# A change to a kernel

A Trainium2 kernel in raw Bass. Each change is traced through the code before it is run; then its result is given, and at the end why.

## The inputs

From the reference program:

~~~python
kernel_name = 'mk_gnn_resnorm_d2_gnn_r8_6b7390'
~~~

The reference program's inputs, by name, type and shape:

~~~text
x: float32 [1250, 512]
src: int32 [21250]
dst: int32 [21250]
edge_weight: float32 [21250]
node_vec1: float32 [1250, 1]
L0_gnn_f_w1: float32 [64, 16]
L0_gnn_f_b1: float32 [16]
L0_gnn_f_w2: float32 [16, 16]
L0_gnn_f_b2: float32 [16]
L0_gnn_s1_w: float32 [4, 16, 512]
L0_gnn_s1_b: float32 [4, 512]
L0_gnn_b1_w: float32 [4, 16, 512]
L0_gnn_b1_b: float32 [4, 512]
L0_gnn_wq: float32 [4, 512, 512]
L0_gnn_bq: float32 [4, 512]
L0_gnn_wk: float32 [4, 512, 512]
L0_gnn_bk: float32 [4, 512]
L0_gnn_wv: float32 [4, 512, 512]
L0_gnn_bv: float32 [4, 512]
L0_gnn_wo: float32 [4, 512, 512]
L0_gnn_bo: float32 [4, 512]
L0_gnn_s2_w: float32 [4, 16, 512]
L0_gnn_s2_b: float32 [4, 512]
L0_gnn_b2_w: float32 [4, 16, 512]
L0_gnn_b2_b: float32 [4, 512]
L0_gnn_m_w1: float32 [4, 512, 512]
L0_gnn_m_b1: float32 [4, 512]
L0_gnn_m_w2: float32 [4, 512, 512]
L0_gnn_m_b2: float32 [4, 512]
L1_gnn_weight: float32 [512, 512]
~~~

## The kernel

This version passes the check below. Parts that the changes do not touch are left out, as marked.

~~~python
# ... lines 1 to 4 stand in the diff
ALU = mybir.AluOpType
ACT = mybir.ActivationFunctionType
AX = mybir.AxisListType
F32 = mybir.dt.float32
F32R = mybir.dt.float32r
BF16 = mybir.dt.bfloat16
F16 = mybir.dt.float16
I32 = mybir.dt.int32
P = 128
N = 1250
NT = -(-N // P)
NP = NT * P
LAST = N - (NT - 1) * P
D = 512
KT = D // P
H = 4
DH = D // H
LAYERS = 4
# ... lines 23 to 25 left out
SCALE = float(DH) ** -0.5
ABSENT = -1e30
E = 21250
GK = 3
GE = GK * P
NG = -(-E // GE)
# ... lines 32 to 45 left out
AHEAD_PIECES = KT + 2
S1, S2, B1, B2, BV = range(5)
KINDS, CKINDS = 5, 4
BIAS_ROWS = 3 * LAYERS * KT
BIG = 3.0e38
# ... lines 51 to 69 stand in the diff
ACT_GROUPS = tuple(j for j in range(8) if j != DVE_GROUP)
TWO_PI = 6.283185307179586
TURN = (6.28125, 2029.0 / 2 ** 20, TWO_PI - 6.28125 - 2029.0 / 2 ** 20)
# ... lines 73 to 83 left out
LBUFS = 4
assert H * NT % LBUFS == 0
QKO = KT
MLP1 = QKO + 3 * H
MLP2 = MLP1 + KT
JOBS_AT = {1: ("v0",), 2: ("v1",), 3: ("v2",), 4: ("qk0",), 5: ("qk1",), 6: ("v3",), 7: ("v4",), 8: ("qk2", "v5"),
           9: ("qk3", "v6", "qk4", "v7")}
# ... lines 91 to 94 left out
PER = dict(
# ... lines 96 to 99 left out
    scores_ready=H * NT, masked=H * NT, exped=H * NT, recip_ready=H * NT,
# ... lines 101 to 105 left out
    piece_hi=4 * H + 2 * KT, piece_split=4 * H + 2 * KT, pads_zero=3,
    bias_cur=1,
)
def build(nc, T, out):
    ctx = ExitStack()
    with ctx:
        def sb(name, shape, dt, c=ctx):
            return c.enter_context(nc.sbuf_tensor(name, shape, dt))
        def sem(name):
            return ctx.enter_context(nc.semaphore(name))
        w_dram = nc.dram_tensor("w_table", [NT, P, N], F32).ap()
        l_dram = nc.dram_tensor("l_table", [NT, P, N], F32).ap()
# ... lines 118 to 122 left out
        bias_all = sb("bias_all", [P, 3, LAYERS, KT], F32)
# ... lines 124 to 142 left out
        with ExitStack() as prep:
            row_raw = sb("row_raw", [KINDS + CKINDS * C16, LAYERS * D], F32, prep)
            row_part = [sb("row_part0", [KINDS + CKINDS * C16, LAYERS * D], BF16, prep)]
# ... lines 146 to 150 left out
        with ExitStack() as prep:
# ... lines 152 to 155 left out
            hcond = sb("hcond", [C16, NP], F32, prep)
        x = sb("x", [P, NT, D], F32)
        with ExitStack() as fin:
# ... lines 159 to 165 stand in the diff
            mw_lo = [sb("mw1_lo", [P, KT, D], F32R, mlp)]
        with ExitStack() as fin:
            res = sb("res", [P, 2, D], F32, fin)
            lw_hi = sb("lw_hi", [P, KT, D], F32R, fin)
            lw_lo = sb("lw_lo", [P, KT, D], F32R, fin)
        q_hi = sb("q_hi", [P, NP], F32R)
        q_lo = sb("q_lo", [P, NP], F32R)
        k_hi = sb("k_hi", [P, NP], F32R)
        k_lo = sb("k_lo", [P, NP], F32R)
# ... lines 175 to 180 left out
        rest_of_counts = sb("rest_of_counts", [P, GAP], F32)
        yT = sb("yT", [P, NT, 2, KT, P], F32R)
        with ExitStack() as prep:
            rest_of_weights = sb("rest_of_weights", [P, V_HEAD], F32, prep)
            with ExitStack() as load:
                iota_i = sb("iota_i", [P, NP], I32, load)
# ... lines 187 to 190 left out
            with ExitStack() as full:
                oh_src = sb("oh_src", [P, P], BF16, full)
                oh_dst = sb("oh_dst", [P, 4, N], BF16, full)
            onehot = sb("onehot", [P, SBUFS, GK, NP], BF16, prep)
# ... lines 195 to 216 left out
        with ExitStack() as prep:
            row_part += [sb(f"row_part{i}", [KINDS + CKINDS * C16, LAYERS * D], BF16, prep) for i in (1, 2)]
            bias_rows = sb("bias_rows", [BIAS_ROWS, P], F32, prep)
# ... lines 220 to 226 left out
        with ExitStack() as prep:
# ... lines 228 to 230 left out
            iota_h = sb("iota_h", [P, NP], F16, prep)
            dist = sb("dist", [P, 2, NP], F16, prep)
# ... lines 233 to 235 left out
        prob = sb("prob", [P, 3, NP], F32)
        ps = ctx.enter_context(nc.psum_tensor("ps", [P, 8 * 512], F32))
        def bank(b, lo=0, hi=512):
            return ps[:, b * 512 + lo:b * 512 + hi]
        S = {name: sem(name) for name in PER}
        piece_in = [sem(f"piece_in{i}") for i in range(2)]
        first_in = [sem(f"first_in{i}") for i in range(AHEAD_PIECES)]
        stacks1_in, stacks2_in, bo_in, b2_in = sem("stacks1_in"), sem("stacks2_in"), sem("bo_in"), sem("b2_in")
        noise_in, f_in, bias_in, x_in, src_in, weight_in, dst_in = (
            sem(n) for n in ("noise_in", "f_in", "bias_in", "x_in", "src_in", "weight_in", "dst_in"))
        pre_set, rows_in, rchain, row_parts, stack_out, stack_set, ones_set = (
            sem(n) for n in ("pre_set", "rows_in", "rchain", "row_parts", "stack_out", "stack_set", "ones_set"))
        pchain, dchain, f_set, sin_ready, emb_ready, hraw, hsilu = (
            sem(n) for n in ("pchain", "dchain", "f_set", "sin_ready", "emb_ready", "hraw", "hsilu"))
        cond_raw, cond_hi, cond_parts, cond_turned, cstack_set, iota_set, iota_cast = (
            sem(n) for n in ("cond_raw", "cond_hi", "cond_parts", "cond_turned", "cstack_set", "iota_set", "iota_cast"))
        zero_source, zero_dma, zero_pool, zero_act = (sem(n) for n in ("zero_source", "zero_dma", "zero_pool", "zero_act"))
        src_cast, off_made, dst_cast, edges_turned, bias_turned, bias_copied, eplan = (
            sem(n) for n in ("src_cast", "off_made", "dst_cast", "edges_turned", "bias_turned", "bias_copied", "eplan"))
# ... lines 255 to 265 stand in the diff
        fvar, x0_bn = sem("fvar"), sem("x0_bn")
        pool_passed, dve_passed, act_passed = sem("pool_passed"), sem("dve_passed"), sem("act_passed")
        z_ready, z_hi_done, z_split, pad_zero = (sem(n) for n in ("z_ready", "z_hi_done", "z_split", "pad_zero"))
        wt_in = [sem(f"wt_in{i}") for i in range(3)]
        wt_turned, wt_hi_done, wt_split, agg_ready, agg_added, res_ready = (sem(n) for n in ("wt_turned", "wt_hi_done", "wt_split", "agg_ready", "agg_added", "res_ready"))
        stored = [sem(f"stored{i}") for i in range(2)]
# ... lines 272 to 278 left out
        def wo_bank(h, t):
            return {NT - 4: 2, NT - 3: 3, NT - 2: 4}.get(t, 7) if h == H - 1 else 7
# ... lines 281 to 286 left out
        NCHUNKS = ((0, 512), (512, HALF), (HALF, HALF + 512), (HALF + 512, NP))
# ... lines 288 to 294 left out
        def pieces(h, g, r):
            if h == H - 1 and g == GROUPS - 1:
                return {0: [MLP1], 1: [MLP1 + 1], 3: [MLP1 + 2]}.get(r, [])
            if r == 1 and g == 0:
                return []
            if r == 3 and g == 0:
                return [QKO + 3 * h + 2]
# ... lines 302 to 307 stand in the diff
            raw = piece[:, n % 2, :]
            if n < QKO:
                return raw, wv_hi[:, n, :], wv_lo[:, n, :]
            if n >= MLP1:
                which, t = divmod(n - MLP1, KT)
                return raw, mw_hi[which][:, t, :], mw_lo[which][:, t, :]
            what = (n - QKO) % 3
            if what == 2:
                return raw, wo_hi[:], wo_lo[:]
            return raw.rearrange("p (t n) -> p t n", t=KT), wqk_hi[:, what], wqk_lo[:, what]
# ... lines 318 to 323 left out
        def _(sp):
# ... lines 325 to 328 left out
                sp.dma_start(dst[FULL_G:NG, 0:TAIL_E], src[rows:E].rearrange("(o e) -> o e", o=1)).then_inc(loaded, 16)
            sp.dma_start(dst_i[FULL_G:NG, TAIL_E:GE],
                         T["dst"][E - (GE - TAIL_E):E].rearrange("(o e) -> o e", o=1)).then_inc(dst_in, 16)
# ... lines 332 to 344 stand in the diff
            for s in S.values():
# ... lines 346 to 351 stand in the diff
            for k, name in enumerate(("s1_w", "s2_w", "b1_w", "b2_w")):
                rows = slice(KINDS + k * C16, KINDS + (k + 1) * C16)
                sp.dma_start(row_raw[rows, :].rearrange("j (l d) -> j l d", l=LAYERS),
# ... lines 355 to 359 left out
            for i, (lo, hi) in enumerate(((0, HALF), (HALF, N))):
# ... lines 361 to 381 left out
            def load_b2(l):
                sp.wait_ge(S["bo_added"], START + l * PER["bo_added"] + NT)
                sp.dma_start(bo_rows[:], T["L0_gnn_m_b2"][bass.ds(l, 1), :].broadcast_to([P, D])).then_inc(b2_in, 16)
            def piece_rows(l, n):
                if QKO <= n < MLP1:
                    h, what = divmod(n - QKO, 3)
# ... lines 388 to 391 left out
                name, t = ("L0_gnn_wv", n) if n < QKO else (("L0_gnn_m_w1", n - MLP1) if n < MLP2 else ("L0_gnn_m_w2", n - MLP2))
                return T[name][bass.ds(l, 1), t * P:(t + 1) * P, :].rearrange("o p n -> p (o n)")
            def load_piece(l, n):
                sp.wait_ge(S["piece_split"], START + l * PER["piece_split"] + n - 1)
                dst = piece[:, n % 2, :]
                if QKO <= n < MLP1 and (n - QKO) % 3 < 2:
                    dst = dst.rearrange("p (t n) -> p t n", t=KT)
                sp.dma_start(dst, piece_rows(l, n)).then_inc(piece_in[n % 2], 16)
            sp.wait_ge(zero_dma, 16 * (len(ZERO_BY_DMA) + 2))
# ... lines 401 to 403 left out
            for n in range(AHEAD_PIECES):
                sp.dma_start(first_raw(n), piece_rows(0, n)).then_inc(first_in[n], 16)
# ... lines 406 to 408 left out
            sp.dma_start(x[0:LAST, NT - 1, :], T["x"][(NT - 1) * P:N, :]).then_inc(x_in, 16)
            def store_weights(i):
                lo, hi = W_PARTS[i]
                sp.dma_start(w_dram[lo:hi].rearrange("t p n -> p t n"), CW[:, 1, lo:hi, :]).then_inc(w_stored[i], 16)
            sp.wait_ge(tables_done, 1)
# ... lines 414 to 449 stand in the diff
                        load_piece(l + 1, n)
                    sp.wait_ge(S["b2_added"], START + l * PER["b2_added"] + NT)
                    load_bo(l + 1)
            for l in range(LAYERS):
                layer(l, l < LAYERS - 1)
            sp.wait_ge(S["masked"], START + LAYERS * PER["masked"])
            for i in range(LBUFS):
                sp.wait_ge(l_in[i], 16 * (LAYERS * H * NT // LBUFS + 1))
            sp.dma_start(x0[:, 0:NT - 1, :], T["x"][0:(NT - 1) * P, :].rearrange("(t p) d -> p t d", p=P)).then_inc(x0_in, 16)
            sp.dma_start(x0[0:LAST, NT - 1, :], T["x"][(NT - 1) * P:N, :]).then_inc(x0_in, 16)
            sp.wait_ge(S["o_ready"], START + LAYERS * PER["o_ready"])
            sp.dma_start(lw_raw[:], T["L1_gnn_weight"].rearrange("(t p) d -> p t d", p=P)).then_inc(lw_in, 16)
            sp.wait_ge(pad_zero, 1)
            for j in range(NT):
                if j >= 3:
                    sp.wait_ge(wt_turned, 3 * (j - 2))
                sp.dma_start(prob[:, j % 3, 0:N], w_dram[j]).then_inc(wt_in[j % 3], 16)
# ... lines 467 to 473 left out
        def _(pool):
# ... lines 475 to 477 left out
            pool.iota(iota_i[:], [[1, NP]], base=0, channel_multiplier=0).then_inc(iota_set, 1)
# ... lines 479 to 481 left out
            for half_, t in ZERO_BY_POOL:
                pool.memset(CW[:, half_, t, :], 0.0).then_inc(zero_pool, 1)
# ... lines 484 to 493 left out
            pool.memset(sin_a[:, N - HALF:HALF], 0.0).then_inc(f_set, 1)
# ... lines 495 to 497 left out
            def link(m):
                link_n[0] += 1
                m.then_inc(pchain, 1)
                pool.wait_ge(pchain, link_n[0])
# ... lines 502 to 507 stand in the diff
                link(pool.tensor_tensor(c32[:, 1], c32[:, 0], cparts[:, :, 0, :], ALU.subtract))
                pool.tensor_copy(cparts[:, :, 3, :], c32[:, 1]).then_inc(cond_parts, 1)
                link(pool.tensor_copy(cparts[:, :, 4, :], c32[:, 1]))
                pool.wait_ge(cond_parts, 1)
                link(pool.tensor_tensor(c32[:, 1], c32[:, 1], cparts[:, :, 3, :], ALU.subtract))
# ... lines 513 to 518 left out
            def weigh(c, lo, hi):
                for part in range(3):
# ... lines 521 to 523 left out
                    m = pool.tensor_tensor(o, oh, wp.unsqueeze(3).to_broadcast([P, hi - lo, GK, WIN]), ALU.mult)
# ... lines 525 to 529 left out
            for c in range(NCH):
# ... lines 531 to 535 left out
                for work in between.get(c, ()):
                    work()
            pool.wait_ge(bias_copied, 1)
            def layer(l, ahead):
                def wait(name, n):
                    pool.wait_ge(S[name], START + l * PER[name] + n)
                def settled():
                    pool.sem_inc(pool_passed, 1)
# ... lines 544 to 547 left out
                    pool.tensor_scalar(rs[:, i:i + 1], mv[:, i, 1:2], EPS, None, ALU.add).then_inc(S["var_eps"], 1)
                    wait("var_eps", n + 1)
                    pool.tensor_tensor(rs[:, i:i + 1], rs[:, i:i + 1], half[:], ALU.pow).then_inc(S["rstd_ready"], 1)
# ... lines 551 to 556 stand in the diff
                    pool.tensor_tensor(x[:, t, :], x[:, t, :], bo_rows[:], ALU.add).then_inc(S["bo_added"], 1)
                def add_b2(t):
                    wait("centered", NT + t + 1)
                    pool.tensor_tensor(x[:, t, :], x[:, t, :], bo_rows[:], ALU.add).then_inc(S["b2_added"], 1)
                def h_rest(c, half_):
                    wait("h_relu", 2 * c + half_ + 1)
                    pool.tensor_tensor(hT_lo[:, c % 2, 2 * half_:2 * half_ + 2, :], h32[:, half_],
                                       hT_hi[:, c % 2, 2 * half_:2 * half_ + 2, :].bitcast(F32), ALU.subtract)\
# ... lines 565 to 568 left out
                pool.tensor_copy(bias[:], bias_all[:, :, bass.ds(l, 1), :].rearrange("p k o t -> p k (o t)")).then_inc(S["bias_cur"], 1)
                for t in range(NT - 1 if l else 0, NT):
                    rsqrt(t)
                    if l == 0 and t == EARLY_STATS - 1:
                        pool.wait_ge(tables_done, 1)
# ... lines 574 to 581 stand in the diff
                pool.wait_ge(bo_in, l * 16 + 16)
                for t in range(NT):
                    add_bo(t)
# ... lines 585 to 614 left out
            for l in range(LAYERS):
                layer(l, l < LAYERS - 1)
            pool.wait_ge(S["m2_ready"], START + LAYERS * NT)
            pool.memset(prob[:, :, N:NP], 0.0).then_inc(pad_zero, 1)
# ... lines 619 to 625 left out
        def _(act):
            act.wait_ge(iota_set, 1)
            for t in ZERO_BY_ACT:
                act.activation(CW[:, 0, t, :], nil[:].to_broadcast([P, N]), ACT.Copy).then_inc(zero_act, 1)
                if t == 0:
                    act.wait_ge(iota_set, 3)
                    act.activation(iota_h[:], iota_i[:], ACT.Copy).then_inc(iota_cast, 1)
                    act.wait_ge(src_in, 32)
                    act.activation(ef[:, 0, :], src_i[:], ACT.Copy).then_inc(src_cast, 1)
                    act.wait_ge(dst_in, 48)
                    act.activation(ef[:, 2, :], dst_i[:], ACT.Copy).then_inc(dst_cast, 1)
            act.wait_ge(iota_cast, 1)
            def distance(group, q):
                act.activation(dist[:, q % 2, :], iota_h[:], ACT.Abs, bias=eT[:, 0, GK - 1, group:group + 1], scale=-1.0)\
# ... lines 640 to 647 stand in the diff
                else:
                    act.wait_ge(rchain, i)
                act.activation(row_part[i][:], row_raw[:], ACT.Copy).then_inc(row_parts, 1)
# ... lines 651 to 657 stand in the diff
            def silu(i):
                lo, hi = NCHUNKS[i]
                act.wait_ge(hraw, i + 1)
                act.activation(hcond[:, lo:hi], ps[0:C16, (6 + i % 2) * 512:(6 + i % 2) * 512 + hi - lo], ACT.Silu, bias=f_b1[:, 0:1])\
                   .then_inc(hsilu, 1)
            def cond_copy():
                act.wait_ge(cond_raw, 1)
                raw = bank(7, 0, NT * C16).rearrange("p (t c) -> p t c", c=C16)
                act.activation(c32[:, 0], raw, ACT.Copy).then_inc(cond_hi, 1)
                act.activation(cparts[:, :, 0:3, :], raw.unsqueeze(2).to_broadcast([P, NT, 3, C16]), ACT.Copy).then_inc(cond_hi, 1)
            def cond_stack():
                act.wait_ge(cond_turned, 1)
                for b, lo, hi in ((6, 0, 8 * P), (7, 8 * P, NP)):
                    act.activation(cstack[0:SLOTS * C16, lo:hi], bank(b).bitcast(BF16)[0:SLOTS * C16, 0:hi - lo], ACT.Copy)\
                       .then_inc(cstack_set, 1)
            between = {6: (biases,), 8: (lambda: row_hi(0),), 13: (sines,), 17: (lambda: silu(0), lambda: silu(1)), 21: (lambda: row_hi(1),),
                       23: (lambda: silu(2), lambda: silu(3)), 28: (cond_copy,), 31: (lambda: row_hi(2),), 39: (cond_stack,),
                       **{44 + 2 * n: (lambda n=n: first_hi(n),) for n in range(AHEAD_PIECES)}}
            act.wait_ge(eplan, 2)
            flag = act.value_load(grow_i[0:1, NG:NG + 1], min_val=0, max_val=1)
            for n in range(NG):
                for work in between.get(n, ()):
# ... lines 680 to 682 left out
                with act.If(flag < 1):
# ... lines 684 to 686 left out
                    act.wait_ge(a_onehot, START + q)
                    if n + 1 < NG:
                        distance(n + 1 if (n + 1) % UNROLL_G != DVE_GROUP else n + 2, q + 1)
                    act.wait_ge(a_dist, START + q + 1)
                    act.wait_ge(e_sum, START + n - AHEAD)
                    act.activation(onehot[:, n % SBUFS, GK - 1, :], dist[:, q % 2, :], ACT.Relu, bias=1.0, scale=-1.0)\
                       .then_inc(a_onehot, 1)
            act.wait_ge(tables_done, 1)
# ... lines 695 to 697 left out
            def log_counts(n):
                t = L_ORDER[n]
                act.activation(CW[:, 0, t, :], CW[:, 0, t, :], ACT.Ln, bias=tiny[:], scale=2.0).then_inc(log_made, 1)
            def layer(l, ahead):
                def wait(name, n):
                    act.wait_ge(S[name], START + l * PER[name] + n)
                def y_hi_(n, after=0):
                    t = n % NT
                    wait("y_turned", after * PER["y_turned"] + n + 1)
                    if l == 0 and n < NT and not after:
                        weights_stored(t)
                    act.activation(y_tile(t)[0], bank(5 + n % 2).rearrange("p (k c) -> p k c", k=KT),
                                   ACT.Copy).then_inc(S["y_hi"], 1)
                def qk_hi_(h, c):
                    wait("qk_ready", GROUPS * h + c + 1)
                    if l == 0 and h == 0:
                        for i in QK_STORES.get(c, ()):
                            act.wait_ge(l_stored[i], 16 * L_STORES[i])
# ... lines 716 to 720 left out
                def v_hi_(t):
# ... lines 722 to 724 left out
                    act.activation(v_hi[:, t, :], bank(job_bank(f"v{t}")), ACT.Copy).then_inc(S["v_hi"], 1)
                def exp(i):
                    wait("masked", i + 1)
# ... lines 728 to 737 stand in the diff
                    if h == H - 1 and g == GROUPS - 1:
                        if r < 2:
                            wait("o_part", r + 1)
# ... lines 741 to 745 left out
                    act.activation(o, i, ACT.Copy).then_inc(S["pt_hi"], 1)
                def o_hi_(h, g):
                    wait("o_ready", GROUPS * h + g + 1)
                    wait("wo_ready", NT * h + 2 * g)
                    act.activation(oT_hi[:], bank(7, 0, PAIR), ACT.Copy).then_inc(S["o_hi"], 1)
# ... lines 751 to 762 left out
                def piece_hi(n, after=0):
                    if n < QKO or n >= MLP2:
                        wait("o_ready", H * GROUPS)
                    elif n >= MLP1:
                        wait("masked", H * NT)
                    elif (n - QKO) % 3 < 2:
                        wait("qk_ready", GROUPS * ((n - QKO) // 3 + after * H))
                    else:
# ... lines 771 to 777 stand in the diff
                    else:
                        qk_hi_(0, int(name[2:]))
                wait("m2_ready", 0)
                wait("bias_cur", 1)
                for t in range(1, NT):
                    if t > 1:
                        y_hi_(t)
                    for name in JOBS_AT.get(t, ()):
                        job_hi(name)
                    if l == 0:
                        for n in ACT_L_AT.get(t, ()):
                            log_counts(n)
# ... lines 790 to 793 left out
                for h in range(H):
                    for g in range(GROUPS):
# ... lines 796 to 801 left out
                        for r in range(5):
# ... lines 803 to 809 left out
                            for n in pieces(h, g, r):
                                piece_hi(n)
# ... lines 812 to 817 left out
                piece_hi(MLP2 - 1)
                y_hi_(NT + 1)
                o_hi_(H - 1, GROUPS - 1)
                for n in range(2):
                    piece_hi(MLP2 + n)
                for c in range(GROUPS):
# ... lines 824 to 829 left out
                    if c == 0:
                        for n in range(2, KT):
                            piece_hi(MLP2 + n)
                    elif ahead and c < GROUPS - 1:
                        piece_hi(2 * c - 2, 1)
                        piece_hi(2 * c - 1, 1)
# ... lines 836 to 838 left out
            for n in range(2):
                for i in ((0, 1, 2), (3,))[n]:
                    log_counts(i)
# ... lines 842 to 847 stand in the diff
                act.wait_ge(lw_turned, t + 1)
                act.activation(lw_hi[:, t, :], bank(5 + t % 2), ACT.Copy).then_inc(lw_hi_done, 1)
            for t in range(NT):
                act.wait_ge(x1_turned, t + 1)
                act.activation(y_tile(t)[0], bank(5 + t % 2).rearrange("p (k c) -> p k c", k=KT), ACT.Copy)\
                   .then_inc(x1_hi, 1)
                if t:
                    act.wait_ge(z_ready, t)
                    act.activation(z_hi[:, t - 1, :], bank(3 + (t - 1) % 2), ACT.Copy).then_inc(z_hi_done, 1)
            act.wait_ge(z_ready, NT)
            act.activation(z_hi[:, NT - 1, :], bank(3 + (NT - 1) % 2), ACT.Copy).then_inc(z_hi_done, 1)
            for j in range(NT):
                for r, (lo, hi) in enumerate(WT_ROUNDS):
# ... lines 861 to 864 left out
                    act.activation(WT_hi[:, j % 2, lo:hi, :], bank(5 + n % 2, 0, (hi - lo) * P).rearrange("p (k c) -> p k c", c=P),
                                   ACT.Copy).then_inc(wt_hi_done, 1)
        @block.vector
        def _(dve):
            dve.memset(ef[:, 3, :], 0.0).then_inc(pre_set, 1)
            dve.memset(CW[:, 1, ZERO_SOURCE, :], 0.0).then_inc(zero_source, 1)
# ... lines 871 to 876 left out
            def link(m):
                link_n[0] += 1
                m.then_inc(dchain, 1)
                dve.wait_ge(dchain, link_n[0])
            dve.wait_ge(dst_cast, 1)
            link(dve.tensor_reduce(gcol[:, 0:1], ef[:, 2, :], AX.X, ALU.min))
            link(dve.tensor_scalar(gcol[:, 0:1], gcol[:, 0:1], float(N - WIN), None, ALU.min))
            dve.tensor_scalar(ef[:, 1, :], ef[:, 2, :], gcol[:, 0:1], None, ALU.subtract).then_inc(off_made, 1)
# ... lines 885 to 909 left out
            def window(c, first):
                off = eT[:, 1, :, first].rearrange("p b g -> p g b")
# ... lines 912 to 927 left out
            dve.wait_ge(zero_dma, 16 * (len(ZERO_BY_DMA) + 2))
            def first_stats(t):
                dve.bn_stats(bn[:, t % 2, :], x[:, t, :]).then_inc(S["bn_done"], 1)
                dve.wait_ge(S["bn_done"], START + t + 1)
                dve.bn_aggr(mv[:, t, :], bn[:, t % 2, :]).then_inc(S["stats_ready"], 1)
            def groups(i):
                for j in range(UNROLL_G):
                    dve.wait_ge(e_sum, START + i * UNROLL_G + j + 1)
# ... lines 936 to 944 left out
                    dve.wait_ge(e_count, START + i * UNROLL_G + j)
# ... lines 946 to 974 left out
            def row_rest(i):
                dve.wait_ge(row_parts, i + 1)
                dve.tensor_tensor(row_raw[:], row_raw[:], row_part[i][:], ALU.subtract).then_inc(rchain, 1)
# ... lines 978 to 982 left out
            for i in range(NG // UNROLL_G - 1):
                for work in between.get(i, ()):
# ... lines 985 to 989 left out
            with dve.If(flag < 1):
                groups(NG // UNROLL_G - 1)
                dve.wait_ge(e_chain, START + 3 * NG)
                dve.wait_ge(e_count, START + NG)
            with dve.Else():
                with dve.Fori(0, NT) as s:
                    with dve.Fori(0, NG) as g:
                        for b in range(GK):
                            step = s * NG * GK + g * GK + b
                            dve.wait_ge(g_chain, START + 3 * step)
                            dve.tensor_scalar(oh_src[:], iota_h[:, bass.ds(s * P, P)], eT[:, 0, b, bass.ds(g, 1)],
                                              None, ALU.is_equal)
                            dve.tensor_scalar(oh_dst[:, 0, :], iota_h[:, 0:N], eT[:, 2, b, bass.ds(g, 1)],
                                              None, ALU.is_equal).then_inc(g_chain, 1)
                            dve.wait_ge(g_chain, START + 3 * step + 1)
                            for part in range(3):
                                m = dve.tensor_tensor(oh_dst[:, 1 + part, :], oh_dst[:, 0, :],
                                                      wpart[:, part, bass.ds(g, 1), b].to_broadcast([P, N]), ALU.mult)
                            m.then_inc(g_onehot, 1)
                            dve.wait_ge(g_sum, step + 1)
                            for k in range(2):
                                dst = CW[:, k, bass.ds(s, 1), :].rearrange("p o n -> p (o n)")
# ... lines 1012 to 1023 stand in the diff
                def rows_of(n):
                    if n < NT:
                        return y1[:, n % 3, :], 2 * (n % 2)
                    return y2[:, n % 2, :], 0
                def center(n):
# ... lines 1029 to 1036 left out
                    dve.scalar_tensor_tensor(out=y, in0=x[:, n % NT, :], scalar=mv[:, n, 0:1], in1=bank(b),
                                             op0=ALU.subtract, op1=ALU.mult).then_inc(S["centered"], 1)
                def norm(n):
# ... lines 1040 to 1042 left out
                    dve.scalar_tensor_tensor(out=y, in0=y, scalar=rs[:, n:n + 1], in1=bank(b + 1),
                                             op0=ALU.mult, op1=ALU.add).then_inc(S["y_ready"], 1)
                def y_lo_(n):
                    wait("y_hi", n + 1)
                    dve.tensor_tensor(y_tile(n % NT)[1], bank(5 + n % 2).rearrange("p (k c) -> p k c", k=KT),
                                      y_tile(n % NT)[0].bitcast(F32), ALU.subtract).then_inc(S["y_split"], 1)
                return wait, center, norm, y_lo_
            def layer(l, ahead):
                wait, center, norm, y_lo_ = normed(l)
                def settled():
                    dve.sem_inc(dve_passed, 1)
# ... lines 1054 to 1065 left out
                def qk_lo_(h, c):
                    wait("qk_hi", GROUPS * h + c + 1)
                    b, at = qk_bank(h, c), 0
                    for i, first_col, end in QK_PARTS[c]:
                        cols = slice(first_col, end)
                        m = dve.scalar_tensor_tensor(out=(q_lo, k_lo)[i][:, cols], in0=bank(b, at, at + end - first_col),
                                                     scalar=bias[:, i, h:h + 1], in1=(q_hi, k_hi)[i][:, cols].bitcast(F32),
                                                     op0=ALU.add, op1=ALU.subtract)
                        at += end - first_col
                    m.then_inc(S["qk_split"], 1)
                def v_lo_(t):
                    wait("v_hi", t + 1)
                    dve.tensor_tensor(v_lo[:, t, :], bank(job_bank(f"v{t}")), v_hi[:, t, :].bitcast(F32),
                                      ALU.subtract).then_inc(S["v_split"], 1)
                def mask(i):
                    wait("scores_ready", i + 1)
# ... lines 1082 to 1093 stand in the diff
                    wait("exped", i + 1)
                    dve.reciprocal(rinv[:, r], rsum[:, r]).then_inc(S["inverted"], 1)
                    wait("inverted", i + 1)
                    dve.scalar_tensor_tensor(out=rnorm[:, i % 8:i % 8 + 1], in0=nmax[:, r], scalar=-ABSENT * SCALE * 0.1, in1=rinv[:, r],
                                             op0=ALU.is_lt, op1=ALU.mult).then_inc(S["recip_ready"], 1)
                def pt_lo_(h, g, r):
# ... lines 1100 to 1103 left out
                    dve.tensor_tensor(lo, i, hi.bitcast(F32), ALU.subtract).then_inc(S["pt_split"], 1)
                def o_lo_(h, g):
                    wait("o_hi", GROUPS * h + g + 1)
                    dve.tensor_tensor(oT_lo[:], bank(7, 0, PAIR), oT_hi[:].bitcast(F32), ALU.subtract).then_inc(S["o_split"], 1)
                def add_wo(h, t):
# ... lines 1109 to 1115 left out
                    dve.scalar_tensor_tensor(out=x[:, t, :], in0=bank(wo_bank(h, t)), scalar=rnorm[:, i % 8:i % 8 + 1], in1=x[:, t, :],
                                             op0=ALU.mult, op1=ALU.add).then_inc(S["x_added"], 1)
                def add_mlp(t):
                    wait("m2_ready", t + 1)
# ... lines 1120 to 1125 stand in the diff
                        qk_lo_(0, int(name[2:]))
                wait("bias_cur", 1)
                for t in range(2, NT):
                    for name in JOBS_AT.get(t - 1, ()):
# ... lines 1130 to 1134 left out
                        norm(t + 2)
                    if l == 0:
                        if EARLY_STATS <= t + 3 < NT:
# ... lines 1138 to 1157 stand in the diff
                        i = NT * h + 2 * g + 2
                        if g:
                            recip(i - 2)
# ... lines 1161 to 1165 left out
                        for r in range(5):
# ... lines 1167 to 1178 left out
                            if r in (0, 2) and not (last and not more):
                                if g:
                                    add_wo(h, 2 * g - 2 + r // 2)
                                elif h:
# ... lines 1183 to 1190 stand in the diff
                            stats(NT + 2 * g - 2)
                            stats(NT + 2 * g - 1)
                    if h < H - 1:
# ... lines 1194 to 1233 left out
            def first(l, step):
                wait, center, norm, y_lo_ = normed(l)
                if step < 2:
                    center(step)
# ... lines 1238 to 1243 stand in the diff
                first(0, step)
            for l in range(LAYERS):
                layer(l, l < LAYERS - 1)
# ... lines 1247 to 1258 left out
            def norm_x1(t):
                dve.wait_ge(frstd, t + 1)
                dve.tensor_scalar(x[:, t, :], x[:, t, :], mv[:, t % 4, 0:1], rs[:, t % 4:t % 4 + 1], ALU.subtract, ALU.mult)\
                   .then_inc(x1_ready, 1)
            def z_lo_(t):
                dve.wait_ge(z_hi_done, t + 1)
                dve.tensor_tensor(z_lo[:, t, :], bank(3 + t % 2), z_hi[:, t, :].bitcast(F32), ALU.subtract).then_inc(z_split, 1)
            dve.wait_ge(S["x_mlp"], START + LAYERS * NT)
            dve.wait_ge(x0_in, 32)
            residual(0)
            for t in range(KT):
                dve.wait_ge(lw_hi_done, t + 1)
                dve.tensor_tensor(lw_lo[:, t, :], bank(5 + t % 2), lw_hi[:, t, :].bitcast(F32), ALU.subtract).then_inc(lw_split, 1)
# ... lines 1272 to 1276 left out
            for t in range(NT):
# ... lines 1278 to 1280 left out
                dve.tensor_tensor(y_tile(t)[1], bank(5 + t % 2).rearrange("p (k c) -> p k c", k=KT),
                                  y_tile(t)[0].bitcast(F32), ALU.subtract).then_inc(x1_split, 1)
# ... lines 1283 to 1289 left out
            def result(j):
# ... lines 1291 to 1294 left out
                dve.tensor_scalar(res[:, j % 2, :], x[:, j, :], mv[:, n % 4, 0:1], rs[:, n % 4:n % 4 + 1],
                                  ALU.subtract, ALU.mult).then_inc(res_ready, 1)
# ... lines 1297 to 1302 left out
            for j in range(NT):
                for r, (lo, hi) in enumerate(WT_ROUNDS):
                    n = 3 * j + r
                    dve.wait_ge(wt_hi_done, n + 1)
                    dve.tensor_tensor(WT_lo[:, j % 2, lo:hi, :], bank(5 + n % 2, 0, (hi - lo) * P).rearrange("p (k c) -> p k c", c=P),
                                      WT_hi[:, j % 2, lo:hi, :].bitcast(F32), ALU.subtract).then_inc(wt_split, 1)
# ... lines 1309 to 1314 left out
        def _(pe):
# ... lines 1316 to 1341 left out
            def turn_biases():
                pe.wait_ge(bias_in, 48)
                pe.transpose(bank(7, 0, BIAS_ROWS), bias_rows[:], ident[0:BIAS_ROWS, 0:BIAS_ROWS]).then_inc(bias_turned, 1)
            def hidden_cond(i):
                lo, hi = NCHUNKS[i]
                if i == 0:
                    pe.wait_ge(f_in, 16 * 5)
                    pe.wait_ge(emb_ready, 1)
                    pe.wait_ge(bias_copied, 1)
# ... lines 1351 to 1354 left out
                mm(ps[0:C16, (6 + i % 2) * 512:(6 + i % 2) * 512 + hi - lo], f_w1[rows, :], sin_a[rows, cols], True, True).then_inc(hraw, 1)
# ... lines 1356 to 1372 left out
            for n in range(NG):
                for work in between.get(n, ()):
                    work()
                with pe.If(flag < 1):
# ... lines 1377 to 1382 left out
                    if n % UNROLL_G != DVE_GROUP:
                        pe.wait_ge(a_onehot, START + n - n // UNROLL_G)
                    pe.wait_ge(e_chain, START + 3 * (n - 1))
                    pe.wait_ge(e_count, START + n - 1)
# ... lines 1387 to 1392 left out
            with pe.If(flag < 1):
                pe.wait_ge(e_chain, START + 3 * (NG - 1))
                pe.wait_ge(e_count, START + NG - 1)
            with pe.Else():
                with pe.Fori(0, NT) as s:
                    with pe.Fori(0, NG) as g:
                        for b in range(GK):
                            step = s * NG * GK + g * GK + b
                            pe.wait_ge(g_onehot, step + 1)
                            pe.wait_ge(g_chain, START + 3 * step)
# ... lines 1403 to 1408 left out
                pe.wait_ge(g_chain, START + 3 * NT * ET)
            pe.wait_ge(cstack_set, 2)
            def normed(l):
                def wait(name, n):
                    pe.wait_ge(S[name], START + l * PER[name] + n)
                def cond(n):
# ... lines 1415 to 1421 left out
                    elif n == NT:
                        wait("masked", H * NT)
# ... lines 1424 to 1428 left out
                def turn_y(n):
# ... lines 1430 to 1434 left out
                    if n in (NT, NT + 1):
                        wait("pt_split", PER["pt_split"] - 1 + n - NT)
# ... lines 1437 to 1443 left out
            def layer(l, ahead):
# ... lines 1445 to 1458 left out
                def qk(h, c):
# ... lines 1460 to 1462 left out
                    elif c < 3:
                        wait("masked", NT * h)
                    else:
                        wait("qk_split", GROUPS * h + c - 2)
                    if c == 0:
                        wait("piece_split", QKO + 3 * h + 2)
# ... lines 1469 to 1476 left out
                def values(t):
                    wait("y_split", t + 1)
                    job_bank_free(f"v{t}")
                    if t == 0:
                        wait("piece_split", QKO)
# ... lines 1482 to 1486 left out
                def scores(i, chunks):
                    for b in chunks:
                        if b in (0, 2, 3):
                            wait("masked", i if b == 2 else max(i - 1, 0))
                        lo, hi = max(b * 512, (i % 2) * N), min((b + 1) * 512, (i % 2 + 1) * N)
                        off = (i % 2) * N
# ... lines 1493 to 1527 left out
                def project(h, g, j):
# ... lines 1529 to 1534 left out
                    if g == 0 and j == 0:
                        wait("piece_split", QKO + 3 * h + 3)
                    cols = slice(j * P, (j + 1) * P)
                    mm3(bank(b), oT_hi[:, cols], oT_lo[:, cols], wo_hi[:], wo_lo[:], True, True).then_inc(S["wo_ready"], 1)
                def hidden(c, half_):
# ... lines 1540 to 1546 left out
                    if n == 0:
                        wait("piece_split", MLP2)
# ... lines 1549 to 1554 left out
                def mlp_out(t):
# ... lines 1556 to 1564 left out
                    if t == 0:
                        wait("piece_split", MLP2 + KT)
# ... lines 1567 to 1668 left out
            pe.wait_ge(tables_done, 1)
# ... lines 1670 to 1674 left out
            pe.wait_ge(S["y_split"], START + LAYERS * PER["y_split"])
# ... lines 1676 to 1744 left out
~~~

## The check

Each version is built for the chip and then run in the instruction-level simulator with its race detector on. The run must end, and the outputs must be finite and agree with the reference within bounds. A version can fail by a data race, a semaphore race, a deadlock, NaN or inf, wrong values, a read of memory that it has not written, or a refusal by the build. The simulator fills memory that was never written with NaN and refuses most reads of bytes that still belong to an earlier tile. The race detector takes semaphore waits and drains, with what follows from them, as order. Queue order serves between TensorE's matmuls and transposes, except in the row-tile case below; on another engine it does not order a compute instruction's write after an earlier compute instruction's read, whatever the distance. It also counts as data races, when nothing orders them, two engines on one PSUM bank and 32-partition quadrant, reads included; two matmuls from different row tiles of one tiling mode into one bank and quadrant; and two Pool instructions in which different Q7 cores both read or both write the same 16 partitions, the cores being counted from each operand's start partition. A wait on an engine's compute instruction covers its earlier compute instructions. Most reads of SBUF or PSUM bytes last written under another tensor's name are refused, padding included.

## Change 1, to the kernel above

~~~diff
--- before.py
+++ after.py
@@ -1,4 +1,3 @@
-import math
 from contextlib import ExitStack
 import concourse.bass as bass
 from concourse import mybir
@@ -51,19 +50,19 @@
 COND_PART = (0, 0, 0, 1, 1, 2)
 WEIGHT_PART = (0, 1, 2, 0, 1, 0)
 START = NT
-GAP = NT * N - 8 * NP
+GAP = NT * N - 4 * N - 4 * NP
 V_HEAD = NT * N - NT * 2 * D
 ZERO_BY_DMA, ZERO_SOURCE = range(7), NT - 1
 ZERO_BY_POOL = ((1, 7), (1, 8), (0, 9))
 ZERO_BY_ACT = range(9)
 W_PARTS = ((0, 2), (8, 10), (2, 4), (4, 6), (6, 8))
-L_ORDER = (4, 5, 6, 7, 8, 0, 1, 2, 3, 9)
-L_STORE = (0, 0, 1, 1, 2, 3, 3, 3, 3, 3)
-L_STORES = (2, 2, 1, 5)
+L_ORDER = (4, 5, 6, 7, 8, 9, 0, 1, 2, 3)
+L_STORE = (0, 0, 1, 1, 2, 2, 3, 4, 5, 6)
+L_STORES = (2, 2, 2, 1, 1, 1, 1)
 QK_STORES = {0: (0,), 1: (1,), 4: (2,)}
-ACT_L_AT = {1: (4,), 2: (5,), 3: (6,), 4: (7, 8), 5: (9,)}
+ACT_L_AT = {1: (6,), 2: (7,), 3: (8,), 4: (9,)}
+FALLS_AT = {"v0": (1, 2, 3), "qk2": (4,), "v5": (5,), "qk3": (6,), "qk4": (7, 8), "v7": (9,)}
 FALL = 2.0e27
-LN2 = math.log(2.0)
 EARLY_STATS = 5
 HALF = NP // 2
 DVE_GROUP = 0
@@ -159,7 +158,7 @@
             x0 = sb("x0", [P, NT, D], F32, fin)
         with ExitStack() as tables:
             CW = sb("CW", [P, 2, NT, N], F32, tables)
-        Lr = sb("Lr", [P, LBUFS, NP], F32)
+        Lr = sb("Lr", [P, LBUFS, N], F32)
         with ExitStack() as mlp:
             y2 = sb("y2", [P, 2, D], F32, mlp)
             mw_hi = [sb("mw1_hi", [P, KT, D], F32R, mlp)]
@@ -255,11 +254,10 @@
         a_dist, a_onehot = sem("a_dist"), sem("a_onehot")
         e_win, e_parts, e_onehot, e_sum, e_count, e_chain = (sem(n) for n in ("e_win", "e_parts", "e_onehot", "e_sum", "e_count", "e_chain"))
         g_chain, g_onehot, g_sum = (sem(n) for n in ("g_chain", "g_onehot", "g_sum"))
-        tables_done, log_made, log_fell, l_made = (sem(n) for n in ("tables_done", "log_made", "log_fell", "l_made"))
+        tables_done, log_made, log_fell = (sem(n) for n in ("tables_done", "log_made", "log_fell"))
         w_stored = [sem(f"w_stored{i}") for i in range(len(W_PARTS))]
         x0_in = sem("x0_in")
         l_stored = [sem(f"l_stored{i}") for i in range(len(L_STORES))]
-        l_out = [sem(f"l_out{i}") for i in range(LBUFS)]
         l_in = [sem(f"l_in{i}") for i in range(LBUFS)]
         lw_in, lw_turned, lw_hi_done, lw_split = (sem(n) for n in ("lw_in", "lw_turned", "lw_hi_done", "lw_split"))
         fchain, fstats, frstd, x1_ready, x1_turned, x1_hi, x1_split = (sem(n) for n in ("fchain", "fstats", "frstd", "x1_ready", "x1_turned", "x1_hi", "x1_split"))
@@ -302,6 +300,10 @@
             if r == 1 and 0 < g < 3 and h < H - 1:
                 return [QKO + 3 * (h + 1) + g - 1]
             return []
+        def fallen(t):
+            return Lr[:, t, :] if t < LBUFS else CW[:, 0, t, :]
+        def is_query(n):
+            return QKO <= n < MLP1 and (n - QKO) % 3 == 0
         def first_raw(n):
             return wv_raw[:, n, :] if n < QKO else wqk_raw[:, n - QKO]
         def piece_parts(n):
@@ -332,13 +334,13 @@
             for s in counted_groups:
                 sp.sem_inc(s, START)
             sp.wait_ge(zero_source, 1)
-            for t in ZERO_BY_DMA:
-                sp.dma_start(CW[:, 1, t, :], CW[:, 1, ZERO_SOURCE, :]).then_inc(zero_dma, 16)
             zeros = CW[:, 1, ZERO_SOURCE, :].bitcast(BF16)
             sp.dma_start(stacks[0:SLOTS * C16, CKINDS:KINDS, :],
                          zeros[0:SLOTS * C16, 0:(KINDS - CKINDS) * D].rearrange("p (k d) -> p k d", d=D)).then_inc(zero_dma, 16)
             sp.dma_start(stacks[SLOTS * C16:STACK, S2 + 1:KINDS, :],
                          zeros[SLOTS * C16:STACK, 0:(KINDS - 1 - S2) * D].rearrange("p (k d) -> p k d", d=D)).then_inc(zero_dma, 16)
+            for t in ZERO_BY_DMA:
+                sp.dma_start(CW[:, 1, t, :], CW[:, 1, ZERO_SOURCE, :]).then_inc(zero_dma, 16)
             sp.wait_ge(ones_set, 1)
             sp.dma_start(stacks[SLOTS * C16:STACK, S1:S2 + 1, :],
                          cstack[SLOTS * C16:STACK, 0:2 * D].rearrange("p (k d) -> p k d", d=D)).then_inc(stack_set, 16)
@@ -346,6 +348,8 @@
                 sp.sem_inc(s, START)
             for s in piece_in:
                 sp.sem_inc(s, 16 * AHEAD_PIECES // 2)
+            for s in l_in:
+                sp.sem_inc(s, 16)
             for i, name in enumerate(("L0_gnn_bq", "L0_gnn_bk", "L0_gnn_m_b1")):
                 rows = slice(i * LAYERS * KT, (i + 1) * LAYERS * KT)
                 sp.dma_start(bias_rows[rows, :], T[name].rearrange("l (t p) -> (l t) p", p=P)).then_inc(bias_in, 16)
@@ -414,36 +418,23 @@
             for i in range(3):
                 store_weights(i)
             for n, t in enumerate(L_ORDER):
-                sp.wait_ge(log_made, n + 1)
-                sp.dma_start(l_dram[t], CW[:, 0, t, :]).then_inc(l_stored[L_STORE[n]], 16)
+                sp.wait_ge(log_fell, n + 1)
+                sp.dma_start(l_dram[t], fallen(t)).then_inc(l_stored[L_STORE[n]], 16)
                 if n in (1, 2):
                     store_weights(n + 2)
             for i, count in enumerate(L_STORES):
                 sp.wait_ge(l_stored[i], 16 * count)
-            for i in range(LBUFS):
-                sp.dma_start(Lr[:, i, 0:N], l_dram[i]).then_inc(l_in[i], 16)
             load_bo(0)
             def layer(l, ahead):
                 sp.wait_ge(S["m2_ready"], START + l * NT)
                 load_stacks(l, slice(S2, CKINDS, 2), slice(S2, CKINDS, 2), stacks2_in)
                 for n in range(AHEAD_PIECES, AHEAD_PIECES + 2):
                     load_piece(l, n)
-                if l == 0:
-                    for i in range(NT + 1):
-                        if i < NT:
-                            sp.wait_ge(l_made, i + 1)
-                            sp.dma_start(l_dram[i], Lr[:, i % LBUFS, 0:N]).then_inc(l_out[i % LBUFS], 16)
-                        if i:
-                            sp.wait_ge(l_out[(i - 1) % LBUFS], 16 * ((i - 1) // LBUFS + 1))
-                            sp.wait_ge(S["masked"], START + i)
-                            sp.dma_start(Lr[:, (i - 1) % LBUFS, 0:N], l_dram[(i + 3) % NT]).then_inc(l_in[(i - 1) % LBUFS], 16)
-                        if i == 4:
-                            load_piece(l, AHEAD_PIECES + 2)
                 if ahead:
                     sp.wait_ge(S["v_ready"], START + l * PER["v_ready"] + NT)
                     start_rows(l + 1)
                 load_b2(l)
-                for n in range(AHEAD_PIECES + 2 + (l == 0), PER["piece_split"]):
+                for n in range(AHEAD_PIECES + 2, PER["piece_split"]):
                     load_piece(l, n)
                 if ahead:
                     for n in range(AHEAD_PIECES):
@@ -502,6 +493,8 @@
             def first_rest(n):
                 pool.wait_ge(S["piece_hi"], START + n + 1)
                 _, hi, lo = piece_parts(n)
+                if is_query(n):
+                    link(pool.tensor_scalar(first_raw(n), first_raw(n), SCALE, None, ALU.mult))
                 pool.tensor_tensor(lo, first_raw(n), hi.bitcast(F32), ALU.subtract).then_inc(S["piece_split"], 1)
             def cond_rest():
                 pool.wait_ge(cond_hi, 2)
@@ -551,6 +544,8 @@
                 def rest(n, after=0):
                     wait("piece_hi", after * PER["piece_hi"] + n + 1)
                     raw, hi, lo = piece_parts(n)
+                    if is_query(n):
+                        link(pool.tensor_scalar(raw, raw, SCALE, None, ALU.mult))
                     pool.tensor_tensor(lo, raw, hi.bitcast(F32), ALU.subtract).then_inc(S["piece_split"], 1)
                 def add_bo(t):
                     wait("centered", t + 1)
@@ -574,8 +569,6 @@
                         for n in range(AHEAD_PIECES):
                             first_rest(n)
                 wait("y_turned", NT)
-                if l == 0:
-                    pool.wait_ge(log_made, NT)
                 settled()
                 for b in range(3):
                     pool.memset(prob[:, b, N:NP], 0.0).then_inc(S["pads_zero"], 1)
@@ -640,8 +633,9 @@
                    .then_inc(a_dist, 1)
             def biases():
                 act.wait_ge(bias_turned, 1)
-                act.activation(bias_all[:].rearrange("p k l t -> p (k l t)"), bank(7, 0, BIAS_ROWS), ACT.Copy)\
-                   .then_inc(bias_copied, 1)
+                of_all = bias_all[:].rearrange("p k l t -> p (k l t)")
+                act.activation(of_all[:, 0:LAYERS * KT], bank(7, 0, LAYERS * KT), ACT.Copy, scale=SCALE)
+                act.activation(of_all[:, LAYERS * KT:BIAS_ROWS], bank(7, LAYERS * KT, BIAS_ROWS), ACT.Copy).then_inc(bias_copied, 1)
             def row_hi(i):
                 if i == 0:
                     act.wait_ge(rows_in, 16 * (KINDS + CKINDS))
@@ -651,7 +645,7 @@
             def first_hi(n):
                 act.wait_ge(first_in[n], 16)
                 _, hi, _ = piece_parts(n)
-                act.activation(hi, first_raw(n), ACT.Copy).then_inc(S["piece_hi"], 1)
+                act.activation(hi, first_raw(n), ACT.Copy, scale=SCALE if is_query(n) else 1.0).then_inc(S["piece_hi"], 1)
             def sines():
                 act.wait_ge(sin_ready, 1)
                 act.activation(sin_a[:], sin_a[:], ACT.Sin).then_inc(emb_ready, 1)
@@ -728,10 +722,10 @@
                     buf = prob[:, i % 3, 0:N]
                     act.activation(buf, buf, ACT.Exp, bias=nmax[:, i % 4:i % 4 + 1], scale=-1.0,
                                    accum_out=rsum[:, i % 4:i % 4 + 1]).then_inc(S["exped"], 1)
-                    if l == 0 and i < NT:
-                        return
                     wait("masked", i + 1)
-                    act.dma_start(Lr[:, i % LBUFS, 0:N], l_dram[(i + LBUFS) % NT]).then_inc(l_in[i % LBUFS], 16)
+                    if l == 0 and i < LBUFS:
+                        act.wait_ge(l_stored[3 + i], 16)
+                    act.dma_start(Lr[:, i % LBUFS, :], l_dram[(i + LBUFS) % NT]).then_inc(l_in[i % LBUFS], 16)
                 def pt_hi_(h, g, r):
                     n = (GROUPS * h + g) * 5 + r
                     wait("turned", n + 1)
@@ -771,7 +765,7 @@
                         wait("wo_ready", NT * ((n - QKO) // 3))
                     act.wait_ge(piece_in[n % 2], (l + after) * 8 * PER["piece_split"] + 16 * (n // 2 + 1))
                     raw, hi, _ = piece_parts(n)
-                    act.activation(hi, raw, ACT.Copy).then_inc(S["piece_hi"], 1)
+                    act.activation(hi, raw, ACT.Copy, scale=SCALE if is_query(n) else 1.0).then_inc(S["piece_hi"], 1)
                 def job_hi(name):
                     if name[0] == "v":
                         v_hi_(int(name[1:]))
@@ -842,6 +836,8 @@
                 act.wait_ge(S["y_turned"], START + n + 1)
                 weights_stored(n)
                 act.activation(y_tile(n)[0], bank(5 + n % 2).rearrange("p (k c) -> p k c", k=KT), ACT.Copy).then_inc(S["y_hi"], 1)
+            for i in (4, 5):
+                log_counts(i)
             for l in range(LAYERS):
                 layer(l, l < LAYERS - 1)
             for t in range(KT):
@@ -1012,12 +1008,10 @@
                                 dve.tensor_tensor(dst, dst, ps[:, k * 1536:k * 1536 + N], ALU.add).then_inc(g_chain, 1)
                 dve.wait_ge(g_chain, START + 3 * NT * ET)
             dve.memset(viol[:], 0.0).then_inc(tables_done, 1)
-            def count_table(i):
-                buf = Lr[:, i % LBUFS, 0:N]
-                dve.wait_ge(l_in[i % LBUFS], 16 * (i // LBUFS + 1))
-                dve.scalar_tensor_tensor(out=buf, in0=buf, scalar=FALL, in1=buf, op0=ALU.mult, op1=ALU.min).then_inc(log_fell, 1)
-                dve.wait_ge(log_fell, i + 1)
-                dve.tensor_scalar(buf, buf, LN2, 1.0 / SCALE, ALU.subtract, ALU.mult).then_inc(l_made, 1)
+            def fall(n):
+                logs = CW[:, 0, L_ORDER[n], :]
+                dve.wait_ge(log_made, n + 1)
+                dve.scalar_tensor_tensor(out=fallen(L_ORDER[n]), in0=logs, scalar=FALL, in1=logs, op0=ALU.mult, op1=ALU.min).then_inc(log_fell, 1)
             def normed(l):
                 def wait(name, n):
                     dve.wait_ge(S[name], START + l * PER[name] + n)
@@ -1082,12 +1076,12 @@
                     if i >= 3:
                         g, j = divmod(i - 3, 2)
                         wait("turned", 5 * g + (5 if j else 3))
-                    if l == 0 and i < NT:
-                        dve.wait_ge(l_made, i + 1)
+                    if l == 0 and i < LBUFS:
+                        dve.wait_ge(log_fell, NT - LBUFS + i + 1)
                     dve.wait_ge(l_in[i % LBUFS], l * (16 * H * NT // LBUFS) + 16 * (i // LBUFS + 1))
                     settled()
                     off = (i % 2) * N
-                    dve.tensor_tensor_reduce(prob[:, i % 3, 0:N], ps[:, off:off + N], Lr[:, i % LBUFS, 0:N], -SCALE, BIG,
+                    dve.tensor_tensor_reduce(prob[:, i % 3, 0:N], ps[:, off:off + N], Lr[:, i % LBUFS, :], -1.0, BIG,
                                              ALU.add, ALU.min, nmax[:, i % 4:i % 4 + 1]).then_inc(S["masked"], 1)
                 def recip(i):
                     r = slice(i % 4, i % 4 + 1)
@@ -1120,6 +1114,9 @@
                     wait("b2_added", t + 1)
                     dve.tensor_tensor(x[:, t, :], bank(4 + 3 * (t % 2)), x[:, t, :], ALU.add).then_inc(S["x_mlp"], 1)
                 def job_lo(name):
+                    if l == 0:
+                        for n in FALLS_AT.get(name, ()):
+                            fall(n)
                     if name[0] == "v":
                         v_lo_(int(name[1:]))
                     else:
@@ -1138,20 +1135,13 @@
                             stats(t + 3)
                     elif t == 3:
                         stats(NT - 1)
-                if l == 0:
-                    for i in range(2):
-                        count_table(i)
                 for name in JOBS_AT[NT - 1]:
                     job_lo(name)
                 mask(0)
-                if l == 0:
-                    count_table(2)
                 recip(0)
                 v_lo_(8)
                 mask(1)
                 v_lo_(9)
-                if l == 0:
-                    count_table(3)
                 for h in range(H):
                     for g in range(GROUPS):
                         last, more = g == GROUPS - 1, h < H - 1
@@ -1183,8 +1173,6 @@
                                     add_wo(h - 1, NT - 2 + r // 2)
                             if r == 1 and not last:
                                 mask(i)
-                            if l == 0 and h == 0 and r in (2, 4) and 4 <= i + 1 + r // 4 < NT:
-                                count_table(i + 1 + r // 4)
                         if not last:
                             mask(i + 1)
                         if g and not last and not more:
@@ -1238,6 +1226,8 @@
                     norm(step)
                 else:
                     center(step)
+                    if l == 0 and step == 2:
+                        fall(0)
                     y_lo_(step - 2)
                     norm(step)
             for step in range(4):
~~~

### Trace

1. Hunks in order.
 - `math` import goes; `LN2` goes with it.
 - `GAP` becomes 12500 - 5000 - 5120 = 2380 (was 2260). `L_ORDER`, `L_STORE`, `L_STORES` and `ACT_L_AT` change; `FALLS_AT` is new.
 - `Lr` shrinks from `[P, 4, NP]` to `[P, 4, N]`: 5120 to 5000 words per partition.
 - `l_made` and `l_out` go.
 - `fallen` and `is_query` are new.
 - SP: zero DMAs reordered; `l_in` gets `sem_inc(s, 16)`; stores wait for `log_fell`; the layer-0 table reload loop goes.
 - Pool: query pieces scaled in place in two places; the `log_made` wait before `settled()` goes.
 - ACT: query biases and query pieces scaled by `SCALE`; reload of `Lr` moves into `exp`; `log_counts(4)` and `log_counts(5)` added.
 - DVE: `count_table` becomes `fall`; `mask` waits for `log_fell` and multiplies by -1.0; `fall` is called from `job_lo` and `first`.

2. Order of the logs. ACT issues `log_counts` 0,1,2, then 3, then 4,5, then 6 to 9 at t = 1 to 4. That is n = 0..9, one `log_made` each. DVE calls `fall(0)` at step 2, 1,2,3 at v0, 4 at qk2, 5 at v5, 6 at qk3, 7,8 at qk4, 9 at v7, which follows `JOBS_AT` in order. Each waits for `log_made` n+1.
 Can this lock? `fall(3)` needs `log_counts(3)`, issued before the layer. `fall(9)` needs ACT's t = 4, and DVE reaches it among the t = 9 jobs. No cycle appears there.

3. Stores on SP. `store_weights(3)` and `(4)` now follow `log_fell` 2 and 3, both made at v0. ACT's `y_hi_(4)` needs part 3, and v0 precedes it without needing it. `qk_hi_(0, 0)` waits for `l_stored[0]` at 32, from falls 0 and 1; c = 1 needs falls 2 and 3; c = 4 needs falls 4 and 5, done by v5. `L_STORES` (2,2,2,1,1,1,1) matches the counts in `L_STORE`. This closes.

4. Overlay of q and k on `CW`. `Lr` now covers words 0 to 4999, exactly tables 0 to 3. `q_hi` is 5000 to 6279, `q_lo` to 7559, `k_hi` to 8839, `k_lo` to 10119. Tables 4 to 7 end at 9999, so `k_lo`'s last 120 words lie in table 8. That table belongs to store 2, which ACT waits for at c = 4. `fallen(t)` for t < 4 reads `CW[:, 0, t, :]` and writes the same bytes as `Lr[:, t, :]`, element on element, after the `log_made` wait. The SP store and `mask` then read them as `Lr`, the last writer's name.

5. `Lr` reloads. `mask(0)` waits for `log_fell` 7, which is table 0, and `l_in[0] >= 16`, met by the `sem_inc`. `exp(0)` waits for `masked` 1 and `l_stored[3]` at 16, then loads `l_dram[4]`, whose store ACT already awaited at qk0. `mask(4)` waits for 32. `exp(6)` reads `l_dram[0]`, covered by `l_stored[3]`; `exp(9)` reads `l_dram[3]`, covered by `l_stored[6]`. Per buffer there are 1 + 4 × 10 increments, and the final wait asks for 16 × 41. The counts agree, and the first DMA increment comes only after the wait for 16 passed.

6. The removed Pool wait. `wait("y_turned", NT)` remains. `turn_y(9)` reuses a bank of `bank(5 + n % 2)` whose earlier tile, 7, had to be evacuated by ACT, after ACT's t = 4 logs. The lines of `turn_y` are left out, but the bank reuse needs that order, so the logs come before the pad memset.

7. Scaling. Pool's in-place `tensor_scalar` on `raw` follows the `piece_hi` wait, so ACT's read is over, and `link` waits for it before the subtraction. Both halves carry `SCALE`, and the query bias too. Dropping `LN2` shifts every log by one constant, which a softmax cancels. The first `biases` activation has no increment; the second's covers it. These close.

8. What else shared the place of `Lr`? The allocation lines are contiguous in the diff: `x0 = sb("x0", [P, NT, D], F32, fin)` in a closed stack, then `CW` in a closed stack, then `Lr`, then `y2` first in the `mlp` stack. So `x0`, `CW` and `Lr` share one base. `x0` takes 10 × 512 = 5120 words. The old `Lr` took 4 × 1280 = 5120, so `x0` fitted exactly over it. The new `Lr` takes 5000, so `y2` and `q_hi` start at word 5000. `x0` words 5000 to 5119, that is `x0[:, 9, 392:512]`, now lie on `y2[:, 0, 0:120]`, on `q_hi[:, 0:120]` and on `res[:, 0, 0:120]`.

9. Is `y2` dead when `x0` is loaded? SP waits for `S["masked"]` of all layers and for `l_in`, then issues `sp.dma_start(x0[0:LAST, NT - 1, :], ...)`. Those waits protect `Lr`. `q_hi` is finished by then, because the last mask follows the last scores. `y2` is not: `rows_of(n)` gives `y2[:, n % 2, :]` for n >= NT, and `cond(NT)` itself waits for `masked` H·NT. So the MLP half of the last layer starts writing `y2` after the event that releases the load.

10. Does SP arrive later by its own queue? In the last layer it first runs `load_piece(l, 23)`, which waits for `piece_split` 22, hence piece 21 = MLP2 + 1. ACT makes its high part after `y_hi_(NT + 1)`. That orders the load after tiles 10 and 11. Tiles 12, 14, 16 and 18 still pass through `y2[:, 0, :]`: `center` writes, `norm` reads and writes, PE reads. Neither the `masked` wait, nor `l_in`, nor piece 21 covers `center(18)`. DVE does not wait for `x0_in` until after `x_mlp` of the last layer. The 98 partitions × 120 words of the DMA are therefore unordered with these accesses. The Trainium skill says the ordering for a DMA is its completion semaphore; none stands between these.

11. `res` over `x0` looks harmless: `res` is written only after the final aggregation, which follows the residual sums.

12. Forecast: the exchange of tables holds, but the shorter `Lr` pulls `y2` under the tail of `x0`. The DMA into `x0` and DVE's work on `y2[:, 0, 0:120]` in the last layer have no order on any schedule. A read under the wrong name or wrong values could follow, but the unordered pair is met first, as a data race.

Verdict before the run: it fails with a data race (chance of passing: 4 in 100).

### Result

The version failed with a data race.

~~~text
RaceCondition: Single-core race (core 0)
WRITE(x0) without proper synchronization with prior op READ(y2) which is PE instruction #10859, but this WRITE is only synchronized with PE instructions through #10829. The current op is SDMA packets on HWDGE queue of SP (qSPDynamicHW) engines 0,1,2,3,4,5,6,7,8,9,10,11,12,13 (#201 on engine 0).
Prior Instruction I-25272 :  PE Matmult wait:S[y_split]>=81 out=[dt.float32@ps_set+2560:[[4096, 128], [1, 128]]] in=[dt.float32@ident_set:[[128, 128], [1, 128]], dt.float32@y2_set:[[1024, 128], [1, 128]]] start_tensor_calc=True stop_tensor_calc=True is_transpose=True tile_size=(128, 128) tile_position=(0, 0) 
Current Instruction I-443 :  SP DMACopy out=[dt.float32@x0_set+4608:[[5120, 98], [1, 512]]] in=[dt.float32@in_x_dram_set+589824:[[512, 98], [1, 512]]] queue=qSPDynamicHW mode=Copy oob_is_err=True cce_op=AluOpType.bypass single_packet=False ant_dge_precooked=True  update:S[x0_in]+=16
~~~

## Trying a fix

Steps 8 to 10 found it. The WRITE, I-443, starts at x0_set+4608 on 98 partitions, which is x0[0:98, 9, :]. The READ, I-25272, is the transpose of y2[:, 0, 0:128] into bank 5; its S[y_split]>=81, or 10 + 3 × 20 + 11, fits tile 12.

~~~diff
--- before.py
+++ after.py
@@ -51,5 +51,5 @@
 WEIGHT_PART = (0, 1, 2, 0, 1, 0)
 START = NT
-GAP = NT * N - 4 * N - 4 * NP
+GAP = NT * N - 8 * NP
 V_HEAD = NT * N - NT * 2 * D
 ZERO_BY_DMA, ZERO_SOURCE = range(7), NT - 1
@@ -160,4 +160,5 @@
             CW = sb("CW", [P, 2, NT, N], F32, tables)
         Lr = sb("Lr", [P, LBUFS, N], F32)
+        rest_of_x0 = sb("rest_of_x0", [P, LBUFS * (NP - N)], F32)
         with ExitStack() as mlp:
             y2 = sb("y2", [P, 2, D], F32, mlp)
~~~

The 120 spare words put `y2`, `q_hi` and `res` back at word 5120, behind all of `x0`, while `Lr` keeps its exact overlay of tables 0 to 3. The total stays 5000 + 120 + 5120 + 2260 = 12500. `k_lo` ends at 10239, in table 8, still covered by store 2. What remains is a fault hidden behind this one in the final stage, likely small because that stage is otherwise unchanged, or wrong values from the scaling. Chance of passing: 90 in 100.

The patched version passed the check.

The run confirms that 120 spare words after `Lr` suffice in the simulator; the patched version was not run on a chip. The patch cures the fault without an added wait. It gives up the 120 words per partition by which `Lr` had shrunk, and `GAP` is 2260 again. The `20` in `10 + 3 × 20 + 11` is a guess: the `y_split` entry of `PER` is left out, so tile 12 is likely, not shown.

## Why change 1 failed

The deciding rule is the check's: a DMA's write and an engine's access to the same bytes need an order made by waits or drains. In the kernel before the change `x0` ended exactly where `Lr` ended, so the waits for `masked` and `l_in`, which retire the tables and the scores, sufficed.

A chip would be exposed too. The Trainium skill's DMA page says that DMA engines do not wait on semaphores and that the issuing sequencer waits before dispatch; no wait on SP holds the load until `y2` is dead. The DMA could overwrite `y2` before PE reads it, or a later `y2` write could spoil `x0`; not run.

The trace in hindsight. Steps 8, 9 and 10 decided it, and they hold. Step 10 lists the PE reads, and the message names one. Step 12 puts DVE's work in front, while the reported pair is the DMA and a PE read.

Step 6 rests on left-out lines of `turn_y`, as it says, and step 3 uses the unseen body of `weights_stored`. The patched version keeps the logs, `fallen`, the `l_in` counts and the query scaling, so those doubts are settled for the simulator.

To carry over. When a change shrinks a buffer that shares its base with a tensor loaded late, compare their ends in words. If other buffers that are used before the tensor's last read now lie under its tail, either the order before the late load must also retire them, or they must be kept apart, for example by spare words.
